# A change to a kernel

A Trainium2 kernel in raw Bass. Each change is traced through the code before it is run; then its result is given, and at the end why.

## The inputs

From the reference program:

~~~python
kernel_name = 'mk_gnn_resnorm_d2_gnn_r16_fe69d6'
_drawn_inputs = setup_inputs
def setup_inputs(seed: int=0):
    np.random.seed(seed)
    _w = jnp.asarray
    def _rec_inputs():
        import jax
        import jax.numpy as jnp
        _gk = jax.random.key(seed)
        x = -0.0004402 + 1 * jax.random.normal(jax.random.fold_in(_gk, 1), (6250, 16), jnp.float32)
        src = jax.random.randint(jax.random.fold_in(_gk, 2), (200000,), 0, 6250, jnp.int32)
        dst = jax.random.randint(jax.random.fold_in(_gk, 3), (200000,), 0, 6250, jnp.int32)
        _o = jnp.argsort(dst, stable=True)
        src = src[_o]
        dst = dst[_o]
        edge_attr_16 = -3.57403e-05 + 0.999761 * jax.random.normal(jax.random.fold_in(_gk, 12), (200000, 16), jnp.float32)
        return (x, src, dst, edge_attr_16)
    x, src, dst, edge_attr_16 = _rec_inputs()
    def _L0_gnn_setup():
        import jax, jax.numpy as jnp
        import numpy as np
        N_NODES = 1875
        N_EDGES = 18750
        IN_FEATS = 16
        OUT_FEATS = 16
        EDGE_DIM = 16
        key = jax.random.key(seed)
        ks = jax.random.split(key, 8)
        feat = jax.random.normal(ks[0], (N_NODES, IN_FEATS), dtype=jnp.float32)
        efeat = jax.random.normal(ks[1], (N_EDGES, EDGE_DIM), dtype=jnp.float32)
        W_msg = jax.random.normal(ks[2], (EDGE_DIM, IN_FEATS * OUT_FEATS), dtype=jnp.float32) * 0.1
        b_msg = jnp.zeros((IN_FEATS * OUT_FEATS,), dtype=jnp.float32)
        W_attn = jax.random.normal(ks[3], (EDGE_DIM, IN_FEATS * OUT_FEATS), dtype=jnp.float32) * 0.1
        b_attn = jnp.zeros((IN_FEATS * OUT_FEATS,), dtype=jnp.float32)
        src = jax.random.randint(ks[4], (N_EDGES,), 0, N_NODES, dtype=jnp.int32)
        dst = jax.random.randint(ks[5], (N_EDGES,), 0, N_NODES, dtype=jnp.int32)
        return {'feat': feat, 'efeat': efeat, 'W_msg': W_msg, 'b_msg': b_msg, 'W_attn': W_attn, 'b_attn': b_attn, 'src': src, 'dst': dst}
    _L0_gnn_all = _L0_gnn_setup()
    _L0_gnn_in = {k: v for k, v in _L0_gnn_all.items() if k in ('W_msg', 'b_msg', 'W_attn', 'b_attn')}
    del _L0_gnn_all
    def _L1_gnn_setup():
        import jax, jax.numpy as jnp
        import numpy as np
        N_NODES = 6250
        N_EDGES = 200000
        D_FEAT = 16
        key = jax.random.key(seed)
        k1, k2, k3 = jax.random.split(key, 3)
        x = jax.random.normal(k1, (N_NODES, D_FEAT), dtype=jnp.float32)
        edge_index = jax.random.randint(k2, (2, N_EDGES), 0, N_NODES, dtype=jnp.int64)
        edge_attr = jax.random.normal(k3, (N_EDGES, D_FEAT), dtype=jnp.float32)
        return {'x': x, 'edge_index': edge_index, 'edge_attr': edge_attr}
    _L1_gnn_all = _L1_gnn_setup()
    _L1_gnn_in = {k: v for k, v in _L1_gnn_all.items() if k in ()}
    del _L1_gnn_all
    return {'x': x, 'src': src, 'dst': dst, 'edge_attr_16': edge_attr_16, 'L0_gnn_W_msg': _L0_gnn_in['W_msg'], 'L0_gnn_b_msg': _L0_gnn_in['b_msg'], 'L0_gnn_W_attn': _L0_gnn_in['W_attn'], 'L0_gnn_b_attn': _L0_gnn_in['b_attn']}
def setup_inputs(seed=0):
    import zlib
    import numpy as np
    out = dict(_drawn_inputs(seed))
    spreads = {'L0_gnn_b_msg': (0.0, 0.1), 'L0_gnn_b_attn': (0.0, 0.1)}
    factors = {}
    for name, (base, spread) in spreads.items():
        noise = np.random.default_rng([zlib.crc32(name.encode()), seed]).standard_normal(out[name].shape)
        drawn = base * np.exp(spread * noise) if base else spread * noise
        out[name] = jnp.asarray(drawn.astype(out[name].dtype))
    for name, factor in factors.items():
        out[name] = (out[name] * factor).astype(out[name].dtype)
    return out
~~~

## The kernel

This version passes the check below. Parts that the changes do not touch are left out, as marked.

~~~python
import concourse.bass as bass
from concourse import mybir
from contextlib import ExitStack
N = 6250
E = 200000
L = 8
NC = 49
NP = 128 * NC
EB = 512
# ... lines 10 to 21 stand in the diff
K = 100
# ... lines 23 to 28 stand in the diff
    RECD = nc.dram_tensor("rec_d", [EP, RW], i32, kind="Internal").ap()
    RTD = nc.dram_tensor("rt_d", [NR, 4], f32, kind="Internal").ap()
    NIDD = nc.dram_tensor("nid_d", [NR + 2], f32, kind="Internal").ap()
    E0D = nc.dram_tensor("e0_d", [NR], f32, kind="Internal").ap()
# ... lines 33 to 38 stand in the diff
        def sb(name, shape, dt=f32):
            return ctx.enter_context(nc.sbuf_tensor(name, shape, dt))
        def sem(name):
            return ctx.enter_context(nc.semaphore(name))
# ... lines 43 to 46 left out
        IDB = sb("IDB", [128, 128], bf16)
# ... lines 48 to 54 left out
        EM = sb("EM", [128, 3, L * 512])
# ... lines 56 to 68 left out
        GI = sb("GI", [128, NC], i32)
        G1 = sb("G1", [128, NC])
        G2 = sb("G2", [128, NC])
        G3 = sb("G3", [128, NC])
# ... lines 73 to 78 stand in the diff
        F5 = EM[:, 2, 2880:3840].rearrange("p (w c) -> p w c", w=4)
# ... lines 80 to 90 left out
        TC = sb("TC", [120, 2, 128])
# ... lines 92 to 95 left out
        E0 = sb("E0", [128, RC], i32)
# ... lines 97 to 120 stand in the diff
        MF = sb("MF", [128, 256])
# ... lines 122 to 127 left out
        EV = sb("EV", [128, 3, L * 16])
        GC = 7
# ... lines 130 to 137 left out
        RSH = sb("RSH", [128, 2, RC + 1])
# ... lines 139 to 146 stand in the diff
        ST = sb("ST", [128, 4, NC])
        RCN2 = sb("RCN2", [128, NC])
        PW = ctx.enter_context(nc.psum_tensor("PW", [128, 4, 512], f32))
        PTB = ctx.enter_context(nc.psum_tensor("PTB", [128, L * 128], bf16))
# ... lines 151 to 171 stand in the diff
            rows_of_all = eng.alloc_register(f"rows_{eng.engine.value}")
            eng.wait_ge(S["v_pc"], 1)
# ... lines 174 to 184 left out
        def _(sp):
            sp.dma_start(CS[:, :], cst).then_inc(S["d_cs"], 16)
# ... lines 187 to 204 stand in the diff
            for k, part in enumerate((0, 0, 0, 1, 1, 2)):
                sp.dma_start(WS[16 * k:16 * k + 16, :], WH[0:16, part, :]).then_inc(S["d_w2"], 16)
            for k in range(3):
# ... lines 208 to 223 stand in the diff
                sp.dma_start(DTD[128 * u:128 * u + 128, :], DNS[:, u % 4, :]).then_inc(d_st[u % 4], 16)
            def masks(t, nt):
                if t < nt:
                    if t >= 3:
# ... lines 228 to 233 stand in the diff
                        for k in range(2):
                            sp.dma_start(FLD[k, 120 * h:120 * h + 120].unsqueeze(1), FLT[:, h, k:k + 1])\
                              .then_inc(S["d_fl"], 16)
                if t == 6:
                    sp.wait_ge(S["d_fl"], 64)
                    for h in range(2):
                        for k in range(2):
                            sp.dma_start(FLG2[:, k, h, :], FLD[k:k + 1, :].broadcast_to([128, RC])).then_inc(S["d_fg"], 16)
                if t == 8:
                    sp.dma_start(tiles[:, NS:RC, :], DI[:, :].unsqueeze(1).broadcast_to([128, RC - NS, DW])).then_inc(S["d_ini"], 16)
# ... lines 244 to 247 left out
            def stored(nt):
                for u in range(nt - 3, nt):
                    store(u)
                for b in range(4):
                    sp.wait_ge(d_st[b], 16 * len(range(b, nt, 4)))
# ... lines 253 to 257 left out
            sp.wait_ge(S["a_fx"], 1)
            sp.dma_start(DTD[NR:NR + RC, :].rearrange("(h t) w -> t h w", h=2), FXS[:, :, :]).then_inc(S["d_fx"], 16)
            sp.wait_ge(S["v_fin"], 1)
            sp.dma_start(out[0:127 * NC, :].rearrange("(p c) k -> p c k", c=NC), Y2[0:127, :, :]).then_inc(S["d_out"], 16)
            sp.dma_start(out[127 * NC:N, :].unsqueeze(0), Y2[127:128, 0:N - 127 * NC, :]).then_inc(S["d_out"], 16)
            sp.wait_ge(S["d_out"], 32)
        @block.gpsimd
        def _(g):
            g.memset(FLW[:, :], 0.0).then_inc(S["g_m"], 1)
            g.wait_ge(S["g_m"], 1)
            flv = FLW[:, :].rearrange("p (i a o) -> p i a o", a=2, o=16)
            g.memset(M1[:, :], -1.0).then_inc(S["g_m"], 1)
            g.memset(DI[:, :], 0.0).then_inc(S["g_m"], 1)
            g.wait_ge(S["g_m"], 3)
# ... lines 272 to 296 stand in the diff
            g.dma_start(NIDD[1:NR + 1].rearrange("(p c) -> p c", c=RC), RN[:, :]).then_inc(S["d_s1"], 16)
            g.dma_start(NIDD[0:1].unsqueeze(0), SENT[:, 0:1]).then_inc(S["d_s1"], 16)
            g.dma_start(NIDD[NR + 1:NR + 2].unsqueeze(0), SENT[:, 1:2]).then_inc(S["d_s1"], 16)
# ... lines 300 to 302 left out
            g.dma_start(TN[:, :, 0:128], v0).then_inc(S["d_tl"], 16)
# ... lines 304 to 349 stand in the diff
            g.wait_ge(S["v_gi"], 1)
            g.wait_ge(S["d_fx"], 16)
            g.wait_ge(S["d_ini"], 32)
            for c in range(NC):
                q = c // GC
                if c % GC == 0 and q >= 2:
                    g.wait_ge(S["v_e"], 5 * (q - 2) + 5)
                    g.wait_ge(S["a_r"], 2 * (q - 2) + 2)
                g.indirect_dma_start(DTT[:, q % 2, c % GC, :], None, DTD,
                                     bass.IndirectOffsetOnAxis(ap=GI[:, c:c + 1], axis=0)).then_inc(d_dt[q % 2], 16)
        @block.scalar
        def _(a):
            a.wait_ge(S["d_w"], 16)
# ... lines 363 to 399 stand in the diff
                 .then_inc(S["a_u"], 1)
# ... lines 401 to 414 stand in the diff
                    evac(t + 1)
                    product(t + 1)
                if t < nt:
                    a.wait_ge(S["v_scan"], 2 * t + 2)
                    a.activation(MC[:, t, :].rearrange("p (h k) -> p h k", k=2),
                                 MT[:, t % 2, :].rearrange("p (h r) -> p h r", r=128)[:, :, 0:128:127], ACT.Copy)\
                     .then_inc(S["a_mc"], 1)
                    e = EM[:, t % 3, :].rearrange("p (x a o) -> p x a o", a=2, o=16)
                    a.wait_ge(S["v_sub"], t + 1)
# ... lines 424 to 431 stand in the diff
                    u = t - 1
                    a.wait_ge(S["p_sum"], u + 1)
# ... lines 434 to 442 stand in the diff
            for k in range(4):
                a.wait_ge(S["v_ex"], k + 1)
                a.activation(SCR[8 + k], SCR[4 + k], ACT.Exp).then_inc(S["a_ex"], 1)
            a.wait_ge(S["p_fx"], 1)
            a.activation(FXS[:, :, :], PW[0:120, :, :].rearrange("p (h b) w -> p h (b w)", h=2)[:, :, 0:DW], ACT.Copy)\
             .then_inc(S["a_fx"], 1)
            for g in range(NG):
                a.wait_ge(d_dt[g % 2], 16 * GC * (g // 2 + 1))
                d = DTT[:, g % 2, :, 0:512].rearrange("p c (a i o) -> p c a i o", a=2, o=16)
                if g >= 1:
                    a.wait_ge(S["a_r"], 2 * g)
                a.activation(LN.rearrange("p (c i o) -> p c i o", i=16, o=16), d[:, :, 0, :, :], ACT.Ln)\
                 .then_inc(S["a_r"], 1)
                a.wait_ge(S["a_r"], 2 * g + 1)
                if g >= 1:
                    a.wait_ge(S["v_e"], 5 * (g - 1) + 3)
                a.activation(RR, LN, ACT.Exp, scale=-1.0).then_inc(S["a_r"], 1)
            for k in range(2):
                a.wait_ge(S["v_var"], k + 1)
                a.activation(ST[:, 2, :], ST[:, 1, :], ACT.Sqrt).then_inc(S["a_z"], 1)
        @block.tensor
        def _(pe):
            pe.wait_ge(S["d_cs"], 16)
            pe.wait_ge(S["v_p"], 1)
            pe.matmul(PMB[:, 0:NB], ONE, FF[:, :], start=True, stop=True).then_inc(S["p_f"], 1)
            pe.wait_ge(S["v_p"], 3)
            pe.matmul(PMB[:, 0:1], TRI, INC[:, NC - 1:NC], start=True, stop=True)
            pe.wait_ge(S["g_m"], 11)
            pe.matmul(PMB[0:1, 1:2], INC[:, NC - 1:NC], DI[:, 0:1], start=True, stop=True).then_inc(S["p_o"], 1)
            pe.wait_ge(S["v_p"], 4)
            pe.transpose(PMB[0:4, 0:128], F4[:, :, RC - 1], IDN).then_inc(S["p_x"], 1)
            pe.wait_ge(S["v_p"], 5)
            pe.transpose(PMB[:, 0:4], CX[:, 0:128], CS[0:4, 0:4]).then_inc(S["p_y"], 1)
            pe.wait_ge(S["d_tl"], 64)
            for h in range(2):
                for k, a in enumerate((TN[:, :, 1:129], TE, TC)):
                    b = (PMB, PDN)[h]
                    pe.transpose(b[:, 128 * k:128 * k + 120], a[:, h, :], CS[0:120, 0:120]).then_inc(S["p_t"], 1)
# ... lines 481 to 498 stand in the diff
                    i = pe.matmul(PW[:, j % 4, :], LT[:, t % 2, 128 * j:128 * j + 128], WS[:, :], start=True, stop=True)
                i.then_inc(S["p_W"], 1)
# ... lines 501 to 509 stand in the diff
                    if j == 4:
                        pe.wait_ge(S["v_gm"], 2 * t + 2)
                    em = EM[:, t % 3, 512 * j:512 * j + 512].rearrange("p (i a o) -> p a i o", a=2, o=16)
                    i = pe.matmul(PDN[:, 0:512], U[:, t % 3, :], em, start=(j == 0), stop=(j == L - 1))
                    if j == L - 1:
                        i.then_inc(S["p_sum"], 1)
            def products(t, nt):
# ... lines 517 to 526 left out
                    pe.transpose(PMB[:, 128:256], MX[:, 128:256], IDN).then_inc(S["p_mT"], 1)
# ... lines 528 to 539 stand in the diff
            T(0)
# ... lines 541 to 559 left out
        def _(v):
# ... lines 561 to 567 left out
            v.tensor_copy(IDB[:, :], IDN).then_inc(S["v_id"], 1)
            v.wait_ge(S["d_f"], 16)
            v.tensor_copy(FF[:, :], FI[:, :]).then_inc(S["v_p"], 1)
            v.wait_ge(S["a_w"], 1)
# ... lines 572 to 597 stand in the diff
                for c in range(5 * g5, 5 * g5 + 5):
                    link(v.tensor_scalar(JK[:, 0:NB], FB[:, :], NVAL[:, c:c + 1], None, ALU.is_lt, ALU.add,
                                         accum_out=BC[:, c:c + 1]))
# ... lines 601 to 615 stand in the diff
            link(v.tensor_copy(TI[:, :], T1[:, :]))
            link(v.tensor_scalar(TJ[:, :], TI[:, :], 3, None, ALU.logical_shift_right))
            link(v.tensor_copy(NRW[:, :], TJ[:, :]))
            v.wait_ge(S["g_m"], 11)
            i = v.tensor_tensor_scan(INC[:, :], NRW[:, :], ZR[:, 0:NC], 0.0, ALU.add, ALU.add)
            i.then_inc(S["v_p"], 2)
            v.wait_ge(S["v_p"], 3)
# ... lines 623 to 626 left out
            link(v.tensor_scalar(NV[:, :, 3], T1[:, :], OFF[:, 0:1], None, ALU.add))
            link(v.tensor_copy(NV[:, :, 0], NVAL[:, 0:NC]))
            link(v.tensor_copy(NV[:, :, 1], SS[:, 0:49]))
# ... lines 630 to 636 stand in the diff
# ... lines 637 to 649 left out
            v.tensor_copy(GI[:, :], G1[:, :]).then_inc(S["v_gi"], 1)
# ... lines 651 to 654 left out
            v.tensor_copy(CY[:, :], F4[:, :, RC - 1]).then_inc(S["v_p"], 1)
            v.wait_ge(S["p_x"], 1)
            link(v.tensor_copy(CT[:, :], PMB[0:4, 0:128]))
            v.tensor_tensor_scan(CX[:, 1:129], CT[:, :], CT[:, :], -1.0, ALU.max, ALU.max).then_inc(S["v_p"], 1)
# ... lines 659 to 664 left out
            link(v.tensor_tensor(R1[:, :], F5[:, 2, :], R2[:, :], ALU.subtract))
            v.tensor_scalar(RCN[:, :], R1[:, :], float(L), 0.0, ALU.min, ALU.max).then_inc(S["v_rr"], 1)
            v.wait_ge(S["v_rr"], 1)
# ... lines 668 to 674 stand in the diff
            v.tensor_tensor(mk[:, :, 1, :], TN[:, :, 1:129], TN[:, :, 0:128], ALU.not_equal).then_inc(S["v_tr"], 1)
            v.tensor_tensor(mk[:, :, 3, :], TN[:, :, 1:129], TN[:, :, 2:130], ALU.not_equal).then_inc(S["v_tr"], 1)
            v.wait_ge(S["v_tr"], 3)
            v.tensor_scalar(mk[:, :, 1, :], mk[:, :, 1, :], BIG, None, ALU.mult).then_inc(S["v_tr"], 1)
            v.tensor_scalar(mk[:, :, 3, :], mk[:, :, 3, :], BIG, None, ALU.mult).then_inc(S["v_tr"], 1)
            v.wait_ge(S["v_tr"], 5)
            v.memset(mk[:, :, 1, 0:1], BIG).then_inc(S["v_tr"], 1)
            v.memset(mk[:, :, 3, 127:128], BIG).then_inc(S["v_tr"], 1)
            v.wait_ge(S["v_tr"], 7)
            v.tensor_copy(mk[:, :, 2, :], mk[:, :, 1, :]).then_inc(S["v_tr"], 1)
            v.tensor_copy(mk[:, :, 4, :], mk[:, :, 3, :]).then_inc(S["v_tr"], 1)
# ... lines 686 to 691 stand in the diff
                b = (PMB, PDN)[h]
                for k, a in enumerate((NID, E0, CNT)):
                    v.tensor_copy(a[:, 120 * h:120 * h + 120], b[:, 128 * k:128 * k + 120]).then_inc(S["v_tr"], 1)
# ... lines 695 to 718 stand in the diff
                    v.tensor_tensor(m4, ea[:, 0:64, :], ea[:, 64:128, :], ALU.max).then_inc(S["v_tree"], 1)
# ... lines 720 to 725 left out
                def gm(u, h):
# ... lines 727 to 732 stand in the diff
                    v.wait_ge(S["p_mT"], t + 1)
                    v.tensor_tensor_scan(MF[:, :], MK[:, b, 128:384], PMB[:, 0:256], BIG, ALU.add, ALU.max)\
                     .then_inc(S["v_scan"], 1)
                    v.wait_ge(S["v_scan"], 2 * t + 1)
                    if t >= 2:
                        v.wait_ge(S["a_mc"], t - 1)
                    v.tensor_tensor_scan(MT[:, e, :][:, ::-1], MK[:, b, 384:640][:, ::-1], MF[:, :][:, ::-1], BIG,
                                         ALU.add, ALU.max).then_inc(S["v_scan"], 1)
                if t >= 1:
                    gm(t - 1, 1)
                if t < nt:
# ... lines 744 to 746 left out
                    v.tensor_tensor(x[:, :, :, 0, :], x[:, :, :, 0, :], mb.unsqueeze(1).broadcast_to([128, L, 16, 16]),
                                    ALU.subtract).then_inc(S["v_sub"], 1)
            def summed(nt):
                v.wait_ge(S["v_gm"], 2 * nt)
                v.wait_ge(S["a_mc"], nt)
                v.wait_ge(S["p_sum"], nt)
# ... lines 753 to 762 left out
            v.tensor_tensor(SCR[4], SCR[0], SCR[2], ALU.subtract).then_inc(S["v_ex"], 1)
# ... lines 764 to 826 left out
def kernel(**inputs):
# ... lines 828 to 830 left out
    x, ea = np.asarray(inputs["x"]), np.asarray(inputs["edge_attr_16"])
    src, dst = np.asarray(inputs["src"]), np.asarray(inputs["dst"])
    xt = np.concatenate([x, np.ones((N, 16), x.dtype)])
# ... lines 834 to 859 left out
~~~

## The check

Each version is built for the chip and then run in the instruction-level simulator with its race detector on. The run must end, and the outputs must be finite and agree with the reference within bounds. A version can fail by a data race, a semaphore race, a deadlock, NaN or inf, wrong values, a read of memory that it has not written, or a refusal by the build. The simulator fills memory that was never written with NaN and refuses most reads of bytes that still belong to an earlier tile.

## Change 1, to the kernel above

~~~diff
--- before.py
+++ after.py
@@ -10,12 +10,15 @@
 NB = 391
 EC = 1563
 EP = 128 * EC
+CH = 32
+NQ = 49
+LEAD = 8
 NT = 239
 NS = 218
 T0 = NS - 2
 RC = 240
 NR = 128 * RC
-RW = 41
+RW = 80
 DW = 640
 MW = 640
 ZROW = NR + RC
@@ -23,6 +26,7 @@
 BIG = -1.0e35
 NONE = 100000.0
 PADS = -1.0e25
+LOW = -3.0e38
 def gnn_kernel(nc, xt, dst, src, ea, wc, cst, out):
     f32, bf16, i32 = mybir.dt.float32, mybir.dt.bfloat16, mybir.dt.int32
     ALU, ACT, AX = mybir.AluOpType, mybir.ActivationFunctionType, mybir.AxisListType
@@ -33,6 +37,7 @@
     CND = nc.dram_tensor("cn_d", [NR], f32, kind="Internal").ap()
     MKD = nc.dram_tensor("mk_d", [RC, MW], f32, kind="Internal").ap()
     FLD = nc.dram_tensor("fl_d", [2, RC], f32, kind="Internal").ap()
+    FLGD = nc.dram_tensor("flg_d", [RC, L * 128], bf16, kind="Internal").ap()
     DTD = nc.dram_tensor("dt_d", [ZROW + 1, DW], f32, kind="Internal").ap()
     ctx = ExitStack()
     with ctx:
@@ -73,6 +78,7 @@
         GJ = sb("GJ", [128, NC], i32)
         GK = sb("GK", [128, NC], i32)
         ZR = sb("ZR", [128, RC])
+        FLGT = EM[0:120, 0, 0:1024].bitcast(bf16).rearrange("p (h j r) -> p h j r", h=2, j=L)
         M1 = EM[:, 2, 0:960]
         RT = EM[:, 2, 960:1920].rearrange("p (c w) -> p c w", w=4)
         F4 = EM[:, 2, 1920:2880].rearrange("p (w c) -> p w c", w=4)
@@ -97,24 +103,20 @@
         CNT = sb("CNT", [128, RC])
         INV = EM[:, 0, 2176:4096].rearrange("p (c j) -> p c j", j=L)
         VAL = sb("VAL", [128, RC, L])
-        INI = sb("INI", [128, RC, L], i32)
-        FLG = sb("FLG", [128, RC, L], bf16)
+        FLO = sb("FLO", [128, RC, L])
         DI = sb("DI", [128, DW])
         WF = sb("WF", [17, 512])
         WH = sb("WH", [17, 3, 512], bf16)
         WD = sb("WD", [17, 512])
         FLW = sb("FLW", [1, 512], bf16)
         WS = sb("WS", [K, 512], bf16)
-        CH = 48
-        chunks = [(o, min(CH, EC - o)) for o in range(0, EC, CH)]
-        XI = EM[:, 0, 0:3 * CH * 16].rearrange("p (b c k) -> p b c k", b=3, k=16)
+        chunks = [(4096 * q, min(CH, EC - CH * q)) for q in range(NQ)]
+        XI = sb("XI", [128, 2, CH, 16])
+        XD = sb("XD", [128, CH, 16])
         SR = sb("SR", [128, EC], i32)
-        XD = EM[:, 0, 3 * CH * 16:5 * CH * 16].rearrange("p (b c k) -> p b c k", b=2, k=16)
-        RB = sb("RB", [128, 3, CH, RW], i32)
+        RB = sb("RB", [128, 2, CH, RW], i32)
         REC = sb("REC", [128, 3, L * RW], i32)
-        IX = sb("IX", [128, 3, L], i32)
-        H = sb("H", [128, 3, L * 16])
-        XP = sb("XP", [128, 2, L, K], bf16)
+        HM = sb("HM", [128, 2, L * 16])
         LT = sb("LT", [K, 2, L * 128], bf16)
         MA = sb("MA", [128, 1024])
         MX = sb("MX", [128, 256])
@@ -139,8 +141,8 @@
         CSH = sb("CSH", [128, 3, 2, RC + 1])
         RBF = RB[:, :, :, :].rearrange("p b c w -> p (b c w)").bitcast(f32)
         LN, TP = RBF[:, 0:256 * GC], RBF[:, 256 * GC:512 * GC]
-        FT, SA = (RBF[:, 512 * GC + 16 * NC * k:512 * GC + 16 * NC * k + 16 * NC].rearrange("p (c k) -> p c k", k=16)
-                  for k in range(2))
+        VALF = VAL[:, :, :].rearrange("p c j -> p (c j)")
+        FT, SA = (VALF[:, 16 * NC * k:16 * NC * k + 16 * NC].rearrange("p (c k) -> p c k", k=16) for k in range(2))
         XN = sb("XN", [128, NC, 16])
         Y = sb("Y", [128, NC, 16])
         Y2 = sb("Y2", [128, NC, 16])
@@ -151,21 +153,21 @@
         PMB = ctx.enter_context(nc.psum_tensor("PMB", [128, 512], f32))
         PDN = ctx.enter_context(nc.psum_tensor("PDN", [128, 1024], f32))
         names = """d_cs d_f d_w d_w2 d_sr d_i0 d_ini d_sc0 d_rl d_s1 d_tl d_mkd d_out d_xn d_fl d_fg d_lr d_fx
-            v_id v_p v_pc v_q v_blk v_rr v_tr v_rb v_w v_x1 v_x3 v_gi
+            v_hm v_id v_p v_pc v_q v_blk v_rr v_tr v_rb v_w v_gi
             v_mult v_tree v_rmax v_scan v_gm v_sub v_ex v_fx v_e v_var v_fin
             p_f p_o p_x p_y p_t p_T p_W p_mT p_S p_MB p_sum p_lr p_fx
-            a_w a_hi a_mid a_fs a_xp a_T a_exp a_mc a_dn a_z a_u a_r a_m a_ex a_fx
-            g_m g_idx g_ev""".split()
+            a_w a_hi a_mid a_fs a_T a_exp a_mc a_dn a_z a_u a_r a_m a_ex a_fx
+            g_m g_ev g_x1 g_x3""".split()
         S = {n: sem(n) for n in names}
-        d_xi = [sem(f"d_xi{i}") for i in range(3)]
-        d_ro = [sem(f"d_ro{i}") for i in range(3)]
+        d_xi = [sem(f"d_xi{i}") for i in range(2)]
+        d_hg = [sem(f"d_hg{i}") for i in range(2)]
+        d_ro = [sem(f"d_ro{i}") for i in range(2)]
         d_bl = [sem(f"d_bl{i}") for i in range(8)]
         d_rec = [sem(f"d_rec{i}") for i in range(3)]
-        d_h = [sem(f"d_h{i}") for i in range(3)]
         d_mk = [sem(f"d_mk{i}") for i in range(3)]
+        d_flg = [sem(f"d_flg{i}") for i in range(2)]
         d_st = [sem(f"d_st{i}") for i in range(4)]
         d_dt = [sem(f"d_dt{i}") for i in range(2)]
-        nq = len(chunks)
         def runs(eng, step, finish):
             for t in range(T0):
                 step(t, NT)
@@ -187,18 +189,27 @@
             sp.dma_start(FI[:, :], dst.rearrange("(b e) -> e b", e=EB)[0:1, :],
                          allow_slow_non_contiguous=True).then_inc(S["d_f"], 16)
             sp.dma_start(WF[:, :], wc).then_inc(S["d_w"], 16)
-            sp.dma_start(SR[:, :], src.rearrange("(p c) -> p c", c=EC)).then_inc(S["d_sr"], 16)
-            eav = ea.rearrange("(p c) k -> p c k", c=EC)
-            recv = RECD.rearrange("(p c) w -> p c w", c=EC)
+            sp.dma_start(SR[:, 0:CH * (NQ - 1)].rearrange("p (q c) -> p q c", c=CH),
+                         src[0:4096 * (NQ - 1)].rearrange("(q p c) -> p q c", p=128, c=CH)).then_inc(S["d_sr"], 16)
+            sp.dma_start(SR[:, CH * (NQ - 1):EC], src[4096 * (NQ - 1):EP].rearrange("(p c) -> p c", p=128))\
+              .then_inc(S["d_sr"], 16)
             def load(q):
                 o, n = chunks[q]
-                if q >= 3:
-                    sp.wait_ge(S["a_hi"], q - 2)
-                    sp.wait_ge(S["a_fs"], 2 * (q - 3) + 2)
-                    sp.wait_ge(S["v_x1"], q - 2)
-                sp.dma_start(XI[:, q % 3, 0:n, :], eav[:, o:o + n, :]).then_inc(d_xi[q % 3], 16)
-            for q in range(3):
-                load(q)
+                if q >= 2:
+                    sp.wait_ge(S["a_hi"], q - 1)
+                    sp.wait_ge(S["a_fs"], q - 1)
+                    sp.wait_ge(S["g_x1"], q - 1)
+                sp.dma_start(XI[:, q % 2, 0:n, :], ea[o:o + 128 * n, :].rearrange("(p c) k -> p c k", p=128))\
+                  .then_inc(d_xi[q % 2], 16)
+            def record(q):
+                o, n = chunks[q]
+                sp.wait_ge(S["a_fs"], q + 1)
+                sp.wait_ge(S["g_x3"], q + 1)
+                sp.wait_ge(d_hg[q % 2], 16 * CH * (q // 2) + 16 * n)
+                sp.dma_start(RECD[o:o + 128 * n, :].rearrange("(p c) w -> p c w", p=128), RB[:, q % 2, 0:n, :])\
+                  .then_inc(d_ro[q % 2], 16)
+            load(0)
+            load(1)
             sp.wait_ge(S["a_w"], 2)
             sp.wait_ge(S["v_w"], 2)
             sp.wait_ge(S["g_m"], 11)
@@ -208,16 +219,12 @@
                 sp.dma_start(WS[96 + k:97 + k, :], WH[16:17, k, :]).then_inc(S["d_w2"], 16)
             sp.dma_start(WS[99:100, :], FLW[:, :]).then_inc(S["d_w2"], 16)
             sp.dma_start(RTD.rearrange("(p c) w -> p (c w)", c=RC), M1[:, :]).then_inc(S["d_i0"], 16)
-            for q, (o, n) in enumerate(chunks):
-                sp.wait_ge(S["a_mid"], q + 1)
-                sp.wait_ge(S["a_fs"], 2 * q + 2)
-                sp.wait_ge(S["v_x3"], q + 1)
-                sp.dma_start(recv[:, o:o + n, :], RB[:, q % 3, 0:n, :]).then_inc(d_ro[q % 3], 16)
-                if q + 3 < nq:
-                    load(q + 3)
+            record(0)
+            load(2)
+            record(1)
             sp.dma_start(DTD[ZROW:ZROW + 1, :], DI[0:1, :]).then_inc(S["d_ini"], 16)
             tiles = DTD[0:NR, :].rearrange("(t r) w -> r t w", r=128)
-            sp.wait_ge(S["d_mkd"], 16)
+            sp.wait_ge(S["d_mkd"], 32)
             sp.dma_start(XN[:, :, :], xt[0:NP, :].rearrange("(p c) k -> p c k", c=NC)).then_inc(S["d_xn"], 16)
             def store(u):
                 sp.wait_ge(S["a_dn"], u + 1)
@@ -228,6 +235,15 @@
                         sp.wait_ge(S["v_scan"], 2 * (t - 3) + 2)
                         sp.wait_ge(S["a_u"], 2 * (t - 2))
                     sp.dma_start(MK[:, t % 3, :], MKD[t:t + 1, :].broadcast_to([128, MW])).then_inc(d_mk[t % 3], 16)
+                if t >= 1:
+                    if t >= 3:
+                        sp.wait_ge(S["p_W"], 4 * (t - 3) + 4)
+                    sp.dma_start(LT[99:100, (t - 1) % 2, :], FLGD[t - 1:t, :]).then_inc(d_flg[(t - 1) % 2], 16)
+                if t % 4 == 2:
+                    if 2 <= (t + 2) // 4 < NQ:
+                        record((t + 2) // 4)
+                    if (t + 10) // 4 < NQ:
+                        load((t + 10) // 4)
                 if t == 4:
                     sp.wait_ge(S["v_tr"], 12)
                     for h in range(2):
@@ -272,25 +288,60 @@
             g.memset(DI[:, 0:256], 1.0).then_inc(S["g_m"], 1)
             g.memset(flv[:, :, 0, :], PADS).then_inc(S["g_m"], 1)
             g.memset(ZR[:, :], 0.0).then_inc(S["g_m"], 1)
-            g.memset(XP[:, :, :, 96:99], 1.0).then_inc(S["g_m"], 1)
+            g.wait_ge(S["g_m"], 6)
+            g.memset(LT[96:99, :, :], 1.0).then_inc(S["g_m"], 1)
+            g.wait_ge(S["g_m"], 7)
             g.memset(CX[:, 0:1], -1.0).then_inc(S["g_m"], 1)
             g.memset(MC[:, :, :], 0.0).then_inc(S["g_m"], 1)
             g.memset(RSH[:, :, 0:1], 0.0).then_inc(S["g_m"], 1)
             g.memset(CSH[:, :, :, 0:1], 0.0).then_inc(S["g_m"], 1)
+            g.wait_ge(S["d_sr"], 32)
+            def feats(q, c0, c1):
+                if q >= 2 and c0 == 0:
+                    g.wait_ge(d_ro[q % 2], 16 * (q // 2))
+                for c in range(c0, min(c1, chunks[q][1])):
+                    g.indirect_dma_start(RB[:, q % 2, c, 64:80].bitcast(f32), None, xt,
+                                         bass.IndirectOffsetOnAxis(ap=SR[:, CH * q + c:CH * q + c + 1], axis=0))\
+                     .then_inc(d_hg[q % 2], 16)
+            def diff(q):
+                n = chunks[q][1]
+                g.wait_ge(S["a_hi"], q + 1)
+                if q >= 1:
+                    g.wait_ge(S["g_x3"], q)
+                g.tensor_tensor(XD[:, 0:n, :], XI[:, q % 2, 0:n, :], RB[:, q % 2, 0:n, 24:32].bitcast(bf16),
+                                ALU.subtract).then_inc(S["g_x1"], 1)
+            def low(q):
+                n = chunks[q][1]
+                g.wait_ge(S["a_mid"], q + 1)
+                g.tensor_tensor(RB[:, q % 2, 0:n, 16:24].bitcast(bf16), XD[:, 0:n, :],
+                                RB[:, q % 2, 0:n, 32:40].bitcast(bf16), ALU.subtract).then_inc(S["g_x3"], 1)
+            feats(0, 0, 6)
             dv = dst.rearrange("(b e) -> b e", e=EB)
             for c in range(50):
+                if c == 8:
+                    feats(0, 6, CH)
+                    diff(0)
+                if c == 16:
+                    low(0)
+                if c == 24:
+                    diff(1)
+                if c == 32:
+                    low(1)
                 g.wait_ge(S["v_q"], c // 5 + 1)
                 if c >= 8:
                     g.wait_ge(S["v_blk"], c - 7)
                 g.indirect_dma_start(BF[:, c % 8, :], None, dv,
                                      bass.IndirectOffsetOnAxis(ap=QI[:, c:c + 1], axis=0)).then_inc(d_bl[c % 8], 16)
+            feats(1, 0, 8)
             g.wait_ge(S["v_pc"], 1)
             g.wait_ge(S["d_i0"], 16)
             for c in range(NC):
                 g.indirect_dma_start(RTD, bass.IndirectOffsetOnAxis(ap=SI[:, c:c + 1], axis=0), NV[:, c, :], None,
                                      bounds_check=NR - 1, oob_is_err=False).then_inc(S["d_sc0"], 16)
+            feats(1, 8, 16)
             g.wait_ge(S["d_sc0"], 16 * NC)
             g.dma_start(RT[:, :, :], RTD.rearrange("(p c) w -> p c w", c=RC)).then_inc(S["d_rl"], 16)
+            feats(1, 16, 24)
             g.wait_ge(S["v_rr"], 3)
             g.dma_start(E0D.rearrange("(p c) -> p c", c=RC), RE[:, :]).then_inc(S["d_s1"], 16)
             g.dma_start(CND.rearrange("(p c) -> p c", c=RC), RCN[:, :]).then_inc(S["d_s1"], 16)
@@ -304,46 +355,42 @@
             g.dma_start(TN[:, :, 128:130], v1[:, :, 126:128]).then_inc(S["d_tl"], 16)
             g.dma_start(TE[:, :, :], E0D.rearrange("(h t r) -> t h r", h=2, r=128)).then_inc(S["d_tl"], 16)
             g.dma_start(TC[:, :, :], CND.rearrange("(h t r) -> t h r", h=2, r=128)).then_inc(S["d_tl"], 16)
+            feats(1, 24, CH)
             g.wait_ge(S["v_tr"], 9)
             g.dma_start(MKD.rearrange("(h t) r -> t h r", h=2), MKT[:, :, :]).then_inc(S["d_mkd"], 16)
-            g.wait_ge(S["d_mkd"], 16)
+            g.wait_ge(S["v_rb"], 1)
+            g.dma_start(FLGD.rearrange("(h t) (j r) -> t h j r", h=2, j=L), FLGT).then_inc(S["d_mkd"], 16)
+            g.wait_ge(S["d_mkd"], 32)
             g.wait_ge(S["v_tr"], 18)
-            for b in range(3):
-                g.wait_ge(d_ro[b], 16 * len(range(b, nq, 3)))
             def rows(t):
+                if t % 4 == 0 and t // 4 < NQ:
+                    g.wait_ge(d_ro[t // 4 % 2], 16 * (t // 8 + 1))
                 if t >= 3:
-                    g.wait_ge(S["a_xp"], 4 * (t - 3) + 4)
+                    g.wait_ge(S["p_T"], t - 2)
+                    g.wait_ge(S["v_hm"], t - 2)
+                    g.wait_ge(S["g_ev"], t - 2)
                 g.indirect_dma_start(REC[:, t % 3, :], None, RECD,
                                      bass.IndirectOffsetOnAxis(ap=E0[:, t:t + 1], axis=0)).then_inc(d_rec[t % 3], 16)
             def gathers(t, nt):
                 if t >= nt:
                     return
                 b = t % 3
-                if t >= 2:
-                    g.wait_ge(S["g_idx"], t - 1)
-                    g.wait_ge(S["g_ev"], t - 1)
                 if t + 1 < nt:
                     rows(t + 1)
+                q, part = (t + LEAD) // 4, (t + LEAD) % 4
+                if q < NQ:
+                    feats(q, 8 * part, 8 * part + 8)
+                    if part == 0:
+                        diff(q)
+                    if part == 3:
+                        low(q)
                 g.wait_ge(d_rec[b], 16 * (t // 3 + 1))
-                rec = REC[:, b, :].rearrange("p (j w) -> p j w", w=RW)
-                if t == 0:
-                    g.wait_ge(S["v_rb"], 1)
-                if t >= 3:
-                    g.wait_ge(d_h[b], 128 * (t // 3))
-                g.tensor_tensor(IX[:, b, :].unsqueeze(2), rec[:, :, 40:41], INI[:, t, :].unsqueeze(2), ALU.add)\
-                    .then_inc(S["g_idx"], 1)
-                g.wait_ge(S["g_idx"], t + 1)
-                if t >= 3:
-                    g.wait_ge(S["v_mult"], 4 * (t - 3) + 4)
-                    g.wait_ge(S["a_m"], t - 2)
-                for j in range(L):
-                    g.indirect_dma_start(H[:, b, 16 * j:16 * j + 16], None, xt,
-                                         bass.IndirectOffsetOnAxis(ap=IX[:, b, j:j + 1], axis=0)).then_inc(d_h[b], 16)
                 if t == 0:
                     g.wait_ge(S["v_rb"], 3)
                 if t >= 3:
                     g.wait_ge(S["p_S"], t - 2)
-                g.tensor_tensor(EV[:, t % 3, :].rearrange("p (j k) -> p j k", k=16), rec[:, :, 0:16].bitcast(f32),
+                rec = REC[:, b, :].rearrange("p (j w) -> p j w", w=RW)
+                g.tensor_tensor(EV[:, b, :].rearrange("p (j k) -> p j k", k=16), rec[:, :, 0:16].bitcast(f32),
                                 VAL[:, t, :].unsqueeze(2).broadcast_to([128, L, 16]), ALU.mult).then_inc(S["g_ev"], 1)
             rows(0)
             runs(g, gathers, lambda nt: None)
@@ -363,37 +410,30 @@
             a.activation(WH[:, 0, :], WF[:, :], ACT.Copy).then_inc(S["a_w"], 1)
             a.wait_ge(S["v_w"], 1)
             a.activation(WH[:, 1, :], WD[:, :], ACT.Copy).then_inc(S["a_w"], 1)
-            a.wait_ge(S["d_sr"], 16)
+            def split(q):
+                n, b = chunks[q][1], q % 2
+                a.wait_ge(d_xi[b], 16 * (q // 2 + 1))
+                if q >= 2:
+                    a.wait_ge(d_ro[b], 16 * (q // 2))
+                his = RB[:, b, 0:n, 16:64].bitcast(bf16).rearrange("p c (k h x) -> p c k h x", k=3, h=2)[:, :, :, 1, :]
+                a.activation(his, XI[:, b, 0:n, :].unsqueeze(2).broadcast_to([128, n, 3, 16]), ACT.Copy)\
+                 .then_inc(S["a_hi"], 1)
+                a.activation(RB[:, b, 0:n, 0:16].bitcast(f32), XI[:, b, 0:n, :], ACT.Copy).then_inc(S["a_fs"], 1)
             def mid(q):
                 n = chunks[q][1]
-                a.wait_ge(S["v_x1"], q + 1)
-                a.activation(RB[:, q % 3, 0:n, 24:32].bitcast(bf16), XD[:, q % 2, 0:n, :], ACT.Copy).then_inc(S["a_mid"], 1)
-            for q, (o, n) in enumerate(chunks):
-                b = q % 3
-                a.wait_ge(d_xi[b], 16 * (q // 3 + 1))
-                if q >= 3:
-                    a.wait_ge(d_ro[b], 16 * (q // 3))
-                a.activation(RB[:, b, 0:n, 16:24].bitcast(bf16), XI[:, b, 0:n, :], ACT.Copy).then_inc(S["a_hi"], 1)
-                if q >= 1:
-                    mid(q - 1)
-                a.activation(RB[:, b, 0:n, 0:16].bitcast(f32), XI[:, b, 0:n, :], ACT.Copy).then_inc(S["a_fs"], 1)
-                a.copy(RB[:, b, 0:n, 40:41], SR[:, o:o + n].unsqueeze(2)).then_inc(S["a_fs"], 1)
-            mid(nq - 1)
-            def expand(t):
-                a.wait_ge(d_rec[t % 3], 16 * (t // 3 + 1))
-                if t >= 2:
-                    a.wait_ge(S["p_T"], t - 1)
-                rec = REC[:, t % 3, :].rearrange("p (j w) -> p j w", w=RW)
-                x = XP[:, t % 2, :, :]
-                a.activation(x[:, :, 0:48], rec[:, :, 16:40].bitcast(bf16), ACT.Copy).then_inc(S["a_xp"], 1)
-                a.activation(x[:, :, 48:80], rec[:, :, 16:32].bitcast(bf16), ACT.Copy).then_inc(S["a_xp"], 1)
-                a.activation(x[:, :, 80:96], rec[:, :, 16:24].bitcast(bf16), ACT.Copy).then_inc(S["a_xp"], 1)
-                a.activation(x[:, :, 99:100], FLG[:, t, :].unsqueeze(2), ACT.Copy).then_inc(S["a_xp"], 1)
+                a.wait_ge(S["g_x1"], q + 1)
+                mids = RB[:, q % 2, 0:n, 32:64].bitcast(bf16).rearrange("p c (k h x) -> p c k h x", k=2, h=2)[:, :, :, 0, :]
+                a.activation(mids, XD[:, 0:n, :].unsqueeze(2).broadcast_to([128, n, 2, 16]), ACT.Copy)\
+                 .then_inc(S["a_mid"], 1)
+            split(0)
+            split(1)
+            mid(0)
+            mid(1)
             def evac(t):
                 a.wait_ge(S["p_T"], t + 1)
                 if t >= 2:
                     a.wait_ge(S["p_W"], 4 * (t - 2) + 4)
-                a.activation(LT[:, t % 2, :], PTB[0:K, :], ACT.Copy).then_inc(S["a_T"], 1)
+                a.activation(LT[0:96, t % 2, :], PTB[0:96, :], ACT.Copy).then_inc(S["a_T"], 1)
             def same(t):
                 a.wait_ge(d_mk[t % 3], 16 * (t // 3 + 1))
                 a.activation(UA[:, :], MK[:, t % 3, 0:128], ACT.Abs, bias=NID[:, t:t + 1], scale=-1.0)\
@@ -401,14 +441,14 @@
                 a.wait_ge(S["a_u"], 2 * t + 1)
                 a.activation(U[:, t % 3, :], UA[:, :], ACT.Relu, bias=1.0, scale=-1.0).then_inc(S["a_u"], 1)
                 a.wait_ge(S["a_u"], 2 * t + 2)
-            a.wait_ge(S["v_rb"], 2)
             a.wait_ge(S["g_m"], 11)
             def product(t):
-                a.wait_ge(d_h[t % 3], 128 * (t // 3 + 1))
+                a.wait_ge(S["v_hm"], t + 1)
                 a.wait_ge(S["p_W"], 4 * t + 2)
-                for i in range(16):
-                    x = a.activation(EM[:, t % 3, 1536 + 32 * i:1568 + 32 * i], PW[:, 3, 32 * i:32 * i + 32], ACT.Copy,
-                                     scale=H[:, t % 3, 48 + i:49 + i])
+                for i in range(32):
+                    x = a.activation(EM[:, t % 3, 1024 + 32 * i:1056 + 32 * i],
+                                     PW[:, 2 + i // 16, 32 * (i % 16):32 * (i % 16) + 32], ACT.Copy,
+                                     scale=HM[:, t % 2, 32 + i:33 + i])
                 x.then_inc(S["a_m"], 1)
             def weights(t, nt):
                 if t + 1 < nt:
@@ -424,8 +464,10 @@
                     for h in range(2):
                         v = e[:, 64 * h:64 * h + 64, 0, :]
                         a.activation(v, v, ACT.Exp).then_inc(S["a_exp"], 1)
-                if t + 2 < nt:
-                    expand(t + 2)
+                if t % 4 == 2 and (t + 10) // 4 < NQ:
+                    split((t + 10) // 4)
+                if t % 4 == 0 and 2 <= (t + 8) // 4 < NQ:
+                    mid((t + 8) // 4)
                 if t + 1 < nt:
                     same(t + 1)
                 if t >= 1:
@@ -434,9 +476,8 @@
                     if u >= 4:
                         a.wait_ge(d_st[u % 4], 16 * (u // 4))
                     a.activation(DNS[:, u % 4, :], PDN[:, 0:DW], ACT.Copy).then_inc(S["a_dn"], 1)
-            expand(0)
             evac(0)
-            expand(1)
+            split(2)
             same(0)
             product(0)
             runs(a, weights, lambda nt: None)
@@ -481,18 +522,21 @@
             pe.wait_ge(S["d_w2"], 160)
             pe.wait_ge(S["v_id"], 1)
             def T(t):
-                pe.wait_ge(S["a_xp"], 4 * t + 4)
+                pe.wait_ge(d_rec[t % 3], 16 * (t // 3 + 1))
                 if t >= 1:
                     pe.wait_ge(S["a_T"], t)
                 for j in range(L):
-                    i = pe.transpose(PTB[0:K, 128 * j:128 * j + 128], XP[:, t % 2, j, :], IDB[:, :])
+                    i = pe.transpose(PTB[0:96, 128 * j:128 * j + 128],
+                                     REC[:, t % 3, RW * j + 16:RW * j + 64].bitcast(bf16), IDB[:, :])
                 i.then_inc(S["p_T"], 1)
             def W(t, k):
                 if k == 0:
                     pe.wait_ge(S["a_T"], t + 1)
-                m = 4 * t + k
-                if m >= 2:
-                    pe.wait_ge(S["v_mult"], m - 1)
+                    pe.wait_ge(d_flg[t % 2], 16 * (t // 2 + 1))
+                if k < 2 and t >= 1:
+                    pe.wait_ge(S["v_mult"], 3 * t - 1 + k)
+                if k == 2:
+                    pe.wait_ge(S["v_mult"], 3 * t + 1)
                 if k == 3:
                     pe.wait_ge(S["a_m"], t + 1)
                 for j in (2 * k, 2 * k + 1):
@@ -501,9 +545,9 @@
             def gsum(t, *slots):
                 for j in slots:
                     if j == 0:
-                        pe.wait_ge(S["v_gm"], 2 * t + 1)
                         if t >= 1:
                             pe.wait_ge(S["a_dn"], t)
+                        pe.wait_ge(S["v_gm"], 2 * t + 1)
                         pe.wait_ge(S["g_ev"], t + 1)
                         pe.matmul(PDN[:, 512:DW], U[:, t % 3, :], EV[:, t % 3, :], start=True, stop=True)\
                           .then_inc(S["p_S"], 1)
@@ -528,12 +572,14 @@
                 if t + 1 < nt:
                     W(t + 1, 0)
                     W(t + 1, 1)
+                if t >= 1:
+                    gsum(t - 1, 0)
                 if t < nt:
                     pe.wait_ge(S["v_scan"], 2 * t + 2)
                     pe.transpose(PMB[:, 256:384], MT[:, t % 2, 0:128], IDN)
                     pe.transpose(PMB[:, 384:512], MT[:, t % 2, 128:256], IDN).then_inc(S["p_MB"], 1)
                 if t >= 1:
-                    gsum(t - 1, 0, 1, 2, 3)
+                    gsum(t - 1, 1, 2, 3)
             def last(nt):
                 gsum(nt - 1, 4, 5, 6, 7)
             pe.wait_ge(S["v_tr"], 18)
@@ -572,26 +618,6 @@
             v.tensor_tensor(WD[:, :], WF[:, :], WH[:, 0, :], ALU.subtract).then_inc(S["v_w"], 1)
             v.wait_ge(S["a_w"], 2)
             v.tensor_tensor(WH[:, 2, :], WD[:, :], WH[:, 1, :], ALU.subtract).then_inc(S["v_w"], 1)
-            def diff(q):
-                n = chunks[q][1]
-                v.wait_ge(S["a_hi"], q + 1)
-                if q >= 2:
-                    v.wait_ge(S["v_x3"], q - 1)
-                v.tensor_tensor(XD[:, q % 2, 0:n, :], XI[:, q % 3, 0:n, :], RB[:, q % 3, 0:n, 16:24].bitcast(bf16),
-                                ALU.subtract).then_inc(S["v_x1"], 1)
-            def low(q):
-                n = chunks[q][1]
-                v.wait_ge(S["a_mid"], q + 1)
-                v.tensor_tensor(RB[:, q % 3, 0:n, 32:40].bitcast(bf16), XD[:, q % 2, 0:n, :],
-                                RB[:, q % 3, 0:n, 24:32].bitcast(bf16), ALU.subtract).then_inc(S["v_x3"], 1)
-            def parts(n):
-                for _ in range(n):
-                    if done[0] < nq:
-                        diff(done[0])
-                    if 1 <= done[0] <= nq:
-                        low(done[0] - 1)
-                    done[0] += 1
-            done = [0]
             v.wait_ge(S["p_f"], 1)
             link(v.tensor_copy(FB[:, :], PMB[:, 0:NB]))
             for g5 in range(10):
@@ -601,15 +627,11 @@
                 s = slice(5 * g5, 5 * g5 + 5)
                 link(v.tensor_scalar(QF[:, s], BC[:, s], 1.0, 0.0, ALU.subtract, ALU.max))
                 v.tensor_copy(QI[:, s], QF[:, s]).then_inc(S["v_q"], 1)
-                if g5 in (0, 1, 3, 5, 7):
-                    parts(1)
             for c in range(50):
                 v.wait_ge(d_bl[c % 8], 16 * (c // 8 + 1))
                 v.tensor_scalar(JK[:, :], BF[:, c % 8, :], NVAL[:, c:c + 1], None, ALU.is_lt, ALU.add,
                                 accum_out=CB[:, c:c + 1]).then_inc(S["v_blk"], 1)
                 v.wait_ge(S["v_blk"], c + 1)
-                if c % 6 == 5:
-                    parts(1)
             link(v.scalar_tensor_tensor(SS[:, :], QF[:, :], float(EB), CB[:, :], ALU.mult, ALU.add))
             link(v.tensor_tensor(DG[:, :], SS[:, 1:50], SS[:, 0:49], ALU.subtract))
             link(v.tensor_scalar(T1[:, :], DG[:, :], 7.0, None, ALU.add))
@@ -630,7 +652,6 @@
             link(v.tensor_copy(NV[:, :, 2], SS[:, 1:50]))
             link(v.tensor_scalar(T1[:, :], NRW[:, :], 0.0, NONE, ALU.is_equal, ALU.mult))
             v.tensor_tensor(SI[:, :], T1[:, :], NV[:, :, 3], ALU.add).then_inc(S["v_pc"], 1)
-            parts(15)
             link(v.tensor_tensor(G1[:, :], NV[:, :, 3], NRW[:, :], ALU.add))
             link(v.tensor_scalar(G1[:, :], G1[:, :], -1.0, 0.0, ALU.add, ALU.max))
             link(v.tensor_copy(GJ[:, :], NV[:, :, 3]))
@@ -668,7 +689,6 @@
             link(v.scalar_tensor_tensor(R1[:, :], R3[:, :], -1.0, R2[:, :], ALU.mult, ALU.mult))
             v.tensor_tensor(RE[:, :], R2[:, :], R1[:, :], ALU.add).then_inc(S["v_rr"], 1)
             v.scalar_tensor_tensor(RN[:, :], R3[:, :], float(N), F5[:, 0, :], ALU.mult, ALU.max).then_inc(S["v_rr"], 1)
-            parts(nq + 1 - done[0])
             v.wait_ge(S["d_tl"], 64)
             mk = MKT[:, :, :].rearrange("t h (k r) -> t h k r", k=5)
             v.tensor_copy(mk[:, :, 0, :], TN[:, :, 1:129]).then_inc(S["v_tr"], 1)
@@ -686,6 +706,9 @@
             v.tensor_tensor(FLT[:, :, 0:1], TN[:, :, 1:2], TN[:, :, 0:1], ALU.is_equal).then_inc(S["v_tr"], 1)
             v.tensor_tensor(FLT[:, :, 1:2], TN[:, :, 128:129], TN[:, :, 1:2], ALU.is_equal).then_inc(S["v_tr"], 1)
             v.wait_ge(S["v_tr"], 11)
+            for j in range(L):
+                x = v.tensor_scalar(FLGT[:, :, j, :], TC[:, :, :], float(j), None, ALU.is_le)
+            x.then_inc(S["v_rb"], 1)
             v.tensor_tensor(FLT[:, :, 1:2], FLT[:, :, 1:2], FLT[:, :, 0:1], ALU.mult).then_inc(S["v_tr"], 1)
             for h in range(2):
                 v.wait_ge(S["p_t"], 3 * h + 3)
@@ -695,24 +718,32 @@
             v.wait_ge(S["v_tr"], 18)
             link(v.tensor_tensor(INV[:, :, :], IO8.unsqueeze(1).broadcast_to([128, RC, L]),
                                  CNT[:, :].unsqueeze(2).broadcast_to([128, RC, L]), ALU.is_ge))
-            v.tensor_scalar(INI[:, :, :], INV[:, :, :], float(N), None, ALU.mult).then_inc(S["v_rb"], 1)
-            v.tensor_copy(FLG[:, :, :], INV[:, :, :]).then_inc(S["v_rb"], 1)
             v.tensor_scalar(VAL[:, :, :], INV[:, :, :], -1.0, 1.0, ALU.mult, ALU.add).then_inc(S["v_rb"], 1)
+            v.wait_ge(S["v_rb"], 2)
+            v.scalar_tensor_tensor(FLO[:, :, :], VAL[:, :, :], LOW, INV[:, :, :], ALU.mult, ALU.add).then_inc(S["v_rb"], 1)
+            v.wait_ge(S["v_rb"], 3)
+            def feat(t):
+                if t >= 2:
+                    v.wait_ge(S["a_m"], t - 1)
+                v.wait_ge(d_rec[t % 3], 16 * (t // 3 + 1))
+                h = REC[:, t % 3, :].rearrange("p (j w) -> p j w", w=RW)[:, :, 64:80].bitcast(f32)
+                v.tensor_tensor(HM[:, t % 2, :].rearrange("p (j k) -> p j k", k=16), h,
+                                FLO[:, t, :].unsqueeze(2).broadcast_to([128, L, 16]), ALU.max).then_inc(S["v_hm"], 1)
+            feat(0)
             def scans(t, nt):
                 b, e = t % 3, t % 2
                 if t < nt:
                     v.wait_ge(d_mk[b], 16 * (t // 3 + 1))
                     if t >= 3:
                         v.wait_ge(S["p_sum"], t - 2)
-                    v.wait_ge(d_h[b], 128 * (t // 3 + 1))
-                    for k in range(4):
-                        n = 1 if k == 1 else 2
+                    v.wait_ge(S["v_hm"], t + 1)
+                    for k in (0, 2, 3):
                         v.wait_ge(S["p_W"], 4 * t + k + 1)
-                        w = PW[:, 2 * (k % 2):2 * (k % 2) + n, :].rearrange("p j (i c) -> p (j i) c", c=32)
-                        hb = H[:, b, 32 * k:32 * k + 16 * n].unsqueeze(2).broadcast_to([128, 16 * n, 32])
-                        v.tensor_tensor(EM[:, b, 1024 * k:1024 * k + 512 * n].rearrange("p (x c) -> p x c", c=32), w, hb,
+                        w = PW[:, 2 * (k % 2):2 * (k % 2) + 2, :].rearrange("p j (i c) -> p (j i) c", c=32)
+                        hb = HM[:, e, 32 * k:32 * k + 32].unsqueeze(2).broadcast_to([128, 32, 32])
+                        v.tensor_tensor(EM[:, b, 1024 * k:1024 * k + 1024].rearrange("p (x c) -> p x c", c=32), w, hb,
                                         ALU.mult).then_inc(S["v_mult"], 1)
-                    v.wait_ge(S["v_mult"], 4 * t + 4)
+                    v.wait_ge(S["v_mult"], 3 * t + 3)
                     v.wait_ge(S["a_m"], t + 1)
                     ea = EM[:, b, :].rearrange("p (x a o) -> p x a o", a=2, o=16)[:, :, 0, :]
                     m4 = MA[:, :].rearrange("p (x o) -> p x o", o=16)
@@ -727,6 +758,8 @@
                     v.wait_ge(S["a_exp"], 2 * u + h + 1)
                     x = EM[:, u % 3, 2048 * h:2048 * h + 2048].rearrange("p (x a o) -> p x a o", a=2, o=16)
                     v.tensor_tensor(x[:, :, 1, :], x[:, :, 1, :], x[:, :, 0, :], ALU.mult).then_inc(S["v_gm"], 1)
+                if t + 1 < nt:
+                    feat(t + 1)
                 if t >= 1:
                     gm(t - 1, 0)
                 if t < nt:
~~~

### Trace

1. Hunks in order.
- Constants: chunks become `(4096*q, min(32, EC-32*q))`, 49 of them; `RW` 41→80; `LOW` is new.
- `FLGD` in DRAM and `FLGT` over `EM[0:120,0,0:1024]` are new.
- `INI`, `FLG`, `IX`, `H`, `XP` go. `FLO`, `HM`, standalone `XI`/`XD`, two-deep `RB` and a wider `REC` arrive; `FT`/`SA` move onto `VAL`.
- Semaphores added: `d_hg`, `d_flg`, `v_hm`, `g_x1`, `g_x3`.
- sp: `SR` by chunk, `load`/`record` spread through `masks`, a flag row into `LT[99:100]`.
- gpsimd: `LT[96:99]` memset, `feats`, `diff`, `low`; `rows` waits per chunk.
- scalar: `split`/`mid`, `LT[0:96]`, 32-column `product`.
- PE: transposes straight from `REC`; new `v_mult` counts; `gsum(t-1, 0)` earlier.
- vector: `FLGT`, `FLO`, `feat`, three multiplies per tile.

2. Space, bytes per partition. Removed: 7680+3840+96+1536+3200+23616+3936 = 43904. Added: `FLO` 7680, `XI` 4096, `XD` 2048, `RB` 20480, `REC` 7680, `HM` 1024 = 43008. The total shrinks. `LN`/`TP` need 3584 words of the 5120 in `RB`; `FT`/`SA` need 1568 of the 1920 in `VAL`.

3. Chunk shapes. q=0..47 have n=32; q=48 has 1563-1536=27, and 196608+128*27=200064=`EP`. `SR[p, 32q+c]` is `src[4096q+32p+c]`, matching the `(p c)` view of `ea` and `RECD`. The last chunk uses c=27 on every side.

4. Record layout against the rows of `WS` (W0,W0,W0,W1,W1,W2). `his` takes h=1: blocks 1,3,5. `mids` takes words 32:64 with h=0: blocks 2,4. `low` writes block 0. The products are low·W0, hi·W0, mid·W0, hi·W1, mid·W1, hi·W2, the same six as before. `diff` reads 24:32 (hi) and `low` subtracts 32:40 (mid). The operands have three free dims at most and all lie in SBUF, legal for GpSimd and ScalarE.

5. Are invalid slots wrong? Earlier the feature was a row of ones; now it is max(h, `FLO`). Valid slots give max(h, -3e38)=h. Invalid ones give max(h,1)≥1, not 1. The attention half there is about -1e25·h, still hugely negative and finite, and beats `BIG` of -1e35 only where nothing valid exists. A real row has a valid slot, so exp gives 0 for the invalid ones and the message half is multiplied by 0. Rows wholly unused give 0 or 1, finite, and belong to the sentinel node. The numbers hold.

6. Does `rows(t)` read records not yet written? Rows are packed (`NRW` is ceil(degree/8), offsets by scan), so row r starts at an edge ≤ 8r and reads to at most 8r+7. Tile t stays below edge 1024(t+1), inside chunk t//4 or an earlier one. The visible lines `R1 = -R3*R2`, `RE = R2+R1` send unused rows to edge 0; the definition of `R3` is left out. Wait: t=0 `d_ro[0]`≥16, t=4 `d_ro[1]`≥16, t=8 `d_ro[0]`≥32, t=192 (q=48) `d_ro[0]`≥400, which is 25 records. The counts match.

7. Are concurrent `record` writes to `RECD` beside a gather a race? The bytes are disjoint by step 6. A detector that took the whole `RECD` for an indirect read would object; the 49 scatters to `RTD`, with no wait between them, pass already. This stays a residual risk.

8. `RB` and `XI` reuse. `split(q)` and `feats(q,0,..)` wait `d_ro[q%2]`≥16(q//2). `load(q)` waits `a_hi`, `a_fs`, `g_x1`≥q-1, hence all readers of q-2. `record(q)` waits `a_fs`, `g_x3` and `d_hg`: q=2 gives 512+512, q=48 gives 16·32·24+16·27=12720. `feats(q+2)` cannot start before `d_ro` of q, so no later completion fills an earlier count. `mid(q)` is covered by `low(q)` waiting `a_mid`. `XD` is rewritten after `g_x3`≥q.

9. Setup deadlock? sp waits in `record(0)` for `feats(0,6,CH)` at c=8 and `low(0)` at c=16; the RTD fill stands before it, so `d_i0` is served. `record(1)` needs `feats(1,24,CH)`, issued after `d_tl` traffic, none of which needs later sp work. `mid(1)` needs `diff(1)` at c=24, which waits `a_hi` and `g_x3` and stands behind block gathers fed by vector. Then `d_mkd`≥32 is met by two DMAs on gpsimd.

10. Steady cycle, chunk q. sp loads at step 4q-10; scalar splits at 4q-10 needing `record(q-2)`, also sp step 4q-10. gpsimd diffs at 4q-8, scalar mids at 4q-8, gpsimd lows at 4q-5, sp records at 4q-2, `rows(4q)` is issued at 4q-1. For q=3: 2, 2, 4, 4, 7, 10, 11. For q=48: 182, 182, 184, 184, 187, 190, 191. sp step s waits only for the scan of tile s-3, so every edge points backward. T0=216 exceeds all of them.

11. Flag row. `masks(t)` writes `LT[99]` for tile t-1 after `p_W`≥4(t-3)+4, tile t-3 of the same slot. `W(t,0)` waits `d_flg[t%2]`≥16(t//2+1): tile 0 16, tile 2 32. PE step t wants flag t+1 from sp step t+2; that asks `v_scan` of tile t-1 and `p_W` of t-1, both already behind PE step t. The sp step body is left out; the final `store(nt-3..)` and `if t < nt` point to steps through nt with stores far enough back. `FLGT` has 2048 bf16 = 2·8·128 in (h j r), matching `128*j`; `is_le` of `TC` to j equals the old `INV`. Other tenants of that `EM` region are left out.

12. PSUM `PW`. Multiplies k=0,2,3 count 3t+1..3t+3. `W(t,0)` on banks 0,1 needs the previous k=2: 3t-1. `W(t,1)` needs 3t. `W(t,2)` needs 3t+1. `W(t,3)` on banks 2,3 needs `a_m` t+1. Scalar reads banks 2,3 while vector reads 0,1. This satisfies the bank × quadrant rule of the Trainium skill's PSUM page.

13. `HM` and `REC`. `feat(t)` waits `a_m`≥t-1, and vector's own reads of tile t-2 lie behind its `v_mult` wait. `rows(t)` waits `p_T`, `v_hm`, `g_ev`≥t-2, all three readers of tile t-3. `product(t+1)` writes the `EM` slot of t-2; scalar's preceding step already waited `p_sum`≥t-1.

14. Removed wait: scalar's `v_rb`≥2 covered `NID`. `evac(0)` waits `p_T`, and PE waited `v_tr`≥18 before `T(0)`, so `same(0)` is ordered. `INV` bytes are guarded through `v_hm`≥1 after `v_rb`≥3. `FLGT` is read by DMA before `d_mkd` 32, before `masks(0)`, before the first multiply.

15. `gsum(t-1, 0)` earlier: its `v_gm` 2t-1 comes from `gm(t-1,0)`, which stands before vector's scan of t and after the `W(t+1,·)` conditions. `a_dn`≥t-1 depends on `p_sum`≥t-1; the lines placing `gsum(t-2,4..7)` are left out, yet `last` implies the start of step t. No cycle shows.

16. Memset counts: the total of `g_m` remains 11, and `LT[96:99]` starts on a quadrant boundary.

17. Weighing: no fault was found. The riskiest new access is the gather from `RECD` while later chunks are being recorded, closed by `g.wait_ge(d_ro[t // 4 % 2], 16 * (t // 8 + 1))` and the 8-edges-per-row bound. The remaining doubt is in left-out step bodies and overlays. The forecast is a pass.

Verdict before the run: it passes the check (chance of passing: 77 in 100).

### Result

The version passed the check. It also gave the right result on a Trainium2 chip.

## Why change 1 passed

A near version failed with a data race:

~~~text
RaceCondition: Single-core race (core 0)
READ(HM) without proper synchronization with prior op WRITE(HM) which is DVE instruction #205, but this READ is only synchronized with DVE instructions through #204.
Prior Instruction I-33177 : DVE TensorTensor wait:S[d_rec0]>=16 out=[dt.float32@HM_set:[[256, 128], [1, 128]]] in=[dt.float32@REC_set+64:[[1920, 128], [80, 8], [1, 16]], dt.float32@FLO_set:[[1920, 128], [1, 8], [0, 16]]] op=AluOpType.max  update:S[v_hm]++1
[cut]
~~~

From that version to this one:

~~~diff
--- before.py
+++ after.py
@@ -737,4 +737,5 @@
                     if t >= 3:
                         v.wait_ge(S["p_sum"], t - 2)
+                    v.wait_ge(S["v_hm"], t + 1)
                     for k in (0, 2, 3):
                         v.wait_ge(S["p_W"], 4 * t + k + 1)
~~~

The easiest place to break is `HM`. `feat(t)` writes it on the vector engine, and the multiplies in `scans` read it through `hb = HM[:, e, ...]` on that same engine. For tile 0 the two stand almost together: `feat(0)` is called just before `scans` is defined.

Queue order does not close this. The Trainium skill's VectorE page says that the DRAIN does not make a same-engine read-after-write safe without a semaphore. The checker applies the same rule here. `v.wait_ge(S["v_hm"], t + 1)` before `for k in (0, 2, 3)` closes it, because `feat` increments `v_hm` once per tile. The other waits there do not cover `feat(0)`: `d_mk` and `p_W` 1 come from the mask DMA and from PE matmuls, and neither waits on `v_hm`.

The near version differs only in lacking that wait. Its message names the write: DVE #205, I-33177, a max with `wait:S[d_rec0]>=16` that increments `v_hm`. This is `feat(0)`. The read is synchronized only through #204. The message does not name the reader, which is likely the k=0 multiply of tile 0. The scalar reader in `product` has its own `v_hm` wait. Whether the near version would read stale data on a chip is not run.

The trace in hindsight. The forecast was right, but no step asked about the risk that the near version exposes. Step 13 comes closest. It orders the overwrite of `HM` through `a_m` and `v_mult`, and never the multiply's read after `feat(t)`. The `v_hm` wait on the vector engine is not cited for that read.

Step 10 is false in "sp step s waits only for the scan of tile s-3". `masks` also waits for `a_u` 2(s-2) and for `p_W` 4(s-3)+4, both for tile s-3, so its edges still point backward.

The other recounts hold, among them 43904 and 43008 bytes, 12720 and 400. The pass settles step 7's doubt about gathers beside records for the checker. Steps 6, 11 and 15 rested partly on left-out lines.

To carry over. When a change adds a small buffer that one vector instruction writes and a later vector instruction reads, look for a semaphore wait on that write before the first read, at the first tile above all. Ordering the overwrite does not order the read.
